# A change to a kernel

A Trainium2 kernel in raw Bass for eight cores. Each change is traced through the code before it is run; then its result is given, and at the end why.

## The inputs

From the reference program:

~~~python
kernel_name = 'mk_recurrent_d1_jaxref_1024_83c431'
def setup_inputs(seed: int = 0):
    np.random.seed(seed)
    _w = jnp.asarray
    def _L0_attn_setup():
        import jax, jax.numpy as jnp
        import numpy as np
        D_MODEL = 1024
        NHEAD = 16
        HEAD_DIM = D_MODEL // NHEAD
        WINDOW = 128
        BATCH = 2
        SEQ = 4096
        def _sliding_window_attention(q, k, v, window):
            B, H, S, D = q.shape
            W = window
            nc = S // W
            qc = q.reshape(B, H, nc, W, D)
            kb = k.reshape(B, H, nc, W, D)
            vb = v.reshape(B, H, nc, W, D)
            kprev = jnp.pad(kb, ((0, 0), (0, 0), (1, 0), (0, 0), (0, 0)))[:, :, :-1]
            vprev = jnp.pad(vb, ((0, 0), (0, 0), (1, 0), (0, 0), (0, 0)))[:, :, :-1]
            k2 = jnp.concatenate([kprev, kb], axis=3)
            v2 = jnp.concatenate([vprev, vb], axis=3)
            scores = jnp.einsum('bhcid,bhcjd->bhcij', qc, k2) / jnp.sqrt(jnp.asarray(D, dtype=q.dtype))
            i = jnp.arange(W)[:, None]
            j = jnp.arange(2 * W)[None, :]
            band = (j >= i + 1) & (j <= i + W)
            c = jnp.arange(nc)[:, None, None]
            valid = band[None] & ((c > 0) | (j[None] >= W))
            neg_inf = jnp.asarray(-jnp.inf, dtype=scores.dtype)
            scores = jnp.where(valid[None, None], scores, neg_inf)
            attn = jax.nn.softmax(scores, axis=-1)
            out = jnp.einsum('bhcij,bhcjd->bhcid', attn, v2)
            return out.reshape(B, H, S, D)
        key = jax.random.key(seed)
        kx, kq, kk, kv, ko = jax.random.split(key, 5)
        scale = 0.02
        return {'x': jax.random.normal(kx, (BATCH, SEQ, D_MODEL), dtype=jnp.float32), 'Wq': jax.random.normal(kq, (D_MODEL, D_MODEL), dtype=jnp.float32) * scale, 'Wk': jax.random.normal(kk, (D_MODEL, D_MODEL), dtype=jnp.float32) * scale, 'Wv': jax.random.normal(kv, (D_MODEL, D_MODEL), dtype=jnp.float32) * scale, 'Wo': jax.random.normal(ko, (D_MODEL, D_MODEL), dtype=jnp.float32) * scale}
    _L0_attn_in = _L0_attn_setup()
    def _L0_ffn_setup():
        import jax, jax.numpy as jnp
        import numpy as np
        INT8_MAX = 127.0
        def _absmax_scale(x, axes):
            amax = jnp.max(jnp.abs(x), axis=axes, keepdims=True)
            return jnp.maximum(amax, 1e-12) / INT8_MAX
        key = jax.random.key(seed)
        k1, k2 = jax.random.split(key)
        lhs = jax.random.normal(k1, (4, 8192, 1024), dtype=jnp.float32)
        rhs = jax.random.normal(k2, (1024, 1024), dtype=jnp.float32)
        return {'lhs': lhs, 'rhs': rhs}
    _L0_ffn_in = _L0_ffn_setup()
    _d = {
        "L0_attn_x": _L0_attn_in["x"],
        "L0_attn_Wq": _L0_attn_in["Wq"],
        "L0_attn_Wk": _L0_attn_in["Wk"],
        "L0_attn_Wv": _L0_attn_in["Wv"],
        "L0_attn_Wo": _L0_attn_in["Wo"],
        "L0_ffn_rhs": _L0_ffn_in["rhs"],
    }
    _x0 = _d["L0_attn_x"]
    _d["L0_attn_x"] = jax.random.normal(jax.random.fold_in(jax.random.key(seed), 1), (16, 2048, 1024), dtype=_x0.dtype)
    del _x0
    return _d
~~~

## The kernel

This version passes the check below. Parts that the changes do not touch are left out, as marked.

~~~python
import numpy as np
import ml_dtypes
import concourse.bass as bass
import concourse.mybir as mybir
from concourse.bass_utils import run_bass_kernel_spmd
from contextlib import ExitStack
F32 = mybir.dt.float32
BF16 = mybir.dt.bfloat16
AF = mybir.ActivationFunctionType
ALU = mybir.AluOpType
AX = mybir.AxisListType
MAGIC = 12582912.0
NC = 32
NSEQ = 16
D = 1024
VW = 16 * 65
XS, XR, QLR, VR, NSM = 4, 3, 6, 6, 6
MEAN, VAR, VE, Y0, YT, RSTD, AMAX, MX, LSH, REC, SQN, BNS = 0, 1, 2, 3, 4, 5, 6, 7, 8, 9, 10, 12
SMW = 24
C_MAGIC, C_NHALF, C_RST, C_RAM, C_RSC, C_RS = 144, 146, 148, 156, 164, 176
NPRE, NTL = 6, 4
class Tokens:
    def __init__(self, named=None):
        self.count = {}
        self.named = named if named is not None else {}
        self.emit = named is not None
    def add(self, sem, n, tag):
        c = self.count.get(sem, 0) + n
        self.count[sem] = c
        if tag is not None:
            self.named[(sem, tag)] = c
def halves(k, *idx):
    return [(k, i, h) for i in idx for h in range(2)]
def slot_gaps(c):
    s = c // 2
    x = [("KQ"[c % 2 == 0], s + 1, g) for g in range(4)]
    v, f, o = halves("V", c + 2), halves("F", c), halves("O", c - 1)
    if c == 0:
        return [[g] + halves("TR", i) for i, g in enumerate(halves("V", 4, 5))]
    if c == 1:
        return [halves("TR", 4, 5), halves("TR", 6, 7) + halves("F", 0)[:1], halves("F", 0, 1)[1:3], f[1:]]
    if c == 2:
        o0 = halves("O", 0)
        return [x[:2], x[2:] + o0[:1], o0[1:] + o[:1], o[1:] + f]
    if c == 3:
        return [x[:2], x[2:], f[:1], f[1:] + o]
    if c == NC - 2:
        return [f[:1], f[1:], o[:1], o[1:]]
    if c == NC - 1:
        return [f[:1], f[1:], o[:1] + [("TA", c, 0)], o[1:] + [("TA", c, 1)]]
    return [x[:2], x[2:] + v[:1], v[1:] + f[:1], f[1:] + o]
def pe_order():
    one = lambda gs: [("G", [g], range(8)) for g in gs]
    ks = lambda k, s: [(k, s, g) for g in range(4)]
    out = one(halves("TX", 0, 1))
    out += [("G", ks("Q", 0), range(5))] + one(halves("TX", 2)) + [("G", ks("Q", 0), range(5, 7))]
    out += one(halves("TX", 3)) + [("G", ks("Q", 0), range(7, 8))]
    out += one(ks("Q", 1)) + one(halves("TL", 0))
    out += [("G", ks("K", 0), range(8))]
    out += one(ks("K", 1)) + one(halves("TL", 1, 2))
    out += [("G", halves("V", 0, 1), range(8))] + one(halves("TX", 4) + halves("V", 2))
    out += one(halves("TX", 5) + halves("TL", 3) + halves("V", 3))
    for c in range(NC):
        for b, gap in enumerate(slot_gaps(c)):
            out.append(("S", c, b))
            if b:
                out.append(("A", c, b - 1))
            elif c:
                out.append(("A", c - 1, 3))
            out += one(gap)
    last = halves("O", NC - 1)
    out += [("A", NC - 1, 3)] + one([("TA", NC - 1, 2)])
    out += [("G", [g], range(6)) for g in last] + one([("TA", NC - 1, 3)])
    out += [("G", [g], range(6, 8)) for g in last]
    return out
def evacuator(g):
    k, i, h = g
    if k in ("TX", "TL", "TR"):
        return "av"[h == 0]
    return "v" if k in "FO" else "a"
def build():
    nc = bass.Bass("TRN2", target_bir_lowering=False)
    dram = lambda n, shp, dt, k="ExternalInput": nc.dram_tensor(n, shp, dt, kind=k).ap()
    x_h = dram("x", [NC * 128, D], F32)
    w_hs = [dram(n, [D, D], F32) for n in ("wqt", "wkt", "wvt", "wot")]
    rhst_h = dram("rhst", [D, D], F32)
    mask_h = dram("mask", [128, 256], BF16)
    ident_h = dram("ident", [128, 128], BF16)
    rs_h = dram("rs_scratch", [D], F32, "Internal")
    y_h = dram("y", [NC * 128, D], F32, "ExternalOutput")
    order = pe_order()
    groups = list(dict.fromkeys(g for o in order if o[0] == "G" for g in o[1]))
    early = [g for g in groups if g[0] in ("TX", "TL")]
    bank, before = {}, {}
    for r, gs in enumerate(([g for g in groups if g not in early], early)):
        for i, g in enumerate(gs):
            bank[g] = 4 * r + i % 4
            if i >= 4:
                before[g] = gs[i - 4]
    with ExitStack() as es:
        sb = lambda n, cols, dt: es.enter_context(nc.sbuf_tensor(n, [128, cols], dt))
# ... lines 102 to 104 left out
        xr = [sb(f"xr{i}", 1024, F32) for i in range(XR)]
# ... lines 106 to 113 left out
        ao = [sb(f"ao{i}", 1024, BF16) for i in range(2)]
        aot = [sb(f"aot{i}", 1024, BF16) for i in range(2)]
        zb, tb = sb("zz", 1024, F32), sb("tt", 1024, F32)
        zz, tt = [[t[:, h * 512:(h + 1) * 512] for h in range(2)] for t in (zb, tb)]
        gg = [sb(f"gg{i}", 1024, F32) for i in range(2)]
        rsb = sb("rsb", 1024, F32)
        mask = sb("mask_s", 256, BF16)
        ident = sb("ident_s", 128, BF16)
        sm = sb("sm", 192, F32)
        ps = lambda n, cols: es.enter_context(nc.psum_tensor(n, [128, cols], F32))
        pj = [ps(f"pj{i}", 512) for i in range(4)]
        psc = ps("psc", 1024)
        pav = [ps(f"pav{i}", 512) for i in range(2)]
        banks = [p[:] for p in pj + pav] + [psc[:, 0:512], psc[:, 512:1024]]
        names = ["t", "a", "v", "p", "lm", "li", "rsw", "rsr", "stl"]
        names += [f"w{w}{k}" for w in "qkvo" for k in range(8)]
        names += [f"lx{i}" for i in range(XS)] + [f"lr{i}" for i in range(XR)] + [f"st{i}" for i in range(XR)]
        names += [f"{n}{i}" for n in ("txn", "tql", "tao") for i in range(2)]
        names += [f"rh{i}" for i in range(7)]
        S = {n: es.enter_context(nc.semaphore("s_" + n)) for n in names}
        nc.const_aps.register(F32, MAGIC, sm[:, C_MAGIC:C_MAGIC + 1])
        block = es.enter_context(nc.Block())
        tok = [Tokens()]
        def op(fn, sem=None, tag=None, n=1):
            if tok[0].emit:
                i = fn()
                if sem is not None:
                    i.then_inc(S[sem], n)
            if sem is not None:
                tok[0].add(sem, n, tag)
        def need(eng, sem, tag):
            if tok[0].emit:
                eng.wait_ge(S[sem], tok[0].named[(sem, tag)])
        def landed(eng, sem, nth):
            if tok[0].emit:
                eng.wait_ge(S[sem], 16 * (nth + 1))
        def own(eng, sem):
            if tok[0].emit:
                eng.wait_ge(S[sem], tok[0].count[sem])
        def col(c, k, n=1):
            b = (c % NSM) * SMW + k
            return sm[:, b:b + n]
        def view(t, off, *dims):
            return bass.AP(t, off, [[t.shape[1], 128]] + [list(d) for d in dims])
        stage = [xr[0], xr[1], xr[2], gg[0], gg[1], zb, tb]
        rst_bf = [aot[0], aot[1], ao[1]]
        def emptied(eng, g):
            need(eng, evacuator(g), ("ev",) + g)
        def load_x(sync, c):
            if c >= XS:
                need(sync, "v", ("ql", c - XS))
            op(lambda: sync.dma_start(xs[c % XS][:], x_h[c * 128:(c + 1) * 128, :]), f"lx{c % XS}", c, 16)
        def load_xr(sync, c):
            if c >= XR:
                landed(sync, f"st{c % XR}", c // XR - 1)
            elif c < 3:
                need(sync, "v", ("rcast", 7))
            op(lambda: sync.dma_start(xr[c % XR][:], x_h[c * 128:(c + 1) * 128, :]), f"lr{c % XR}", c, 16)
        def t_xn(sync, c):
            need(sync, "v", ("xn", c))
            sp = c // 2 - 2
            need(sync, "t", ("V", 2 * sp + 1, 1))
            need(sync, "t", ("K", sp, 3))
            o = view(xnt[(c // 2) % 2], (c % 2) * 128, (256, 8), (1, 128))
            op(lambda: sync.dma_start_transpose(o, view(xnr[c % 2], 0, (128, 8), (1, 128))), f"txn{c % 2}", c, 16)
        def t_ql(sync, c):
            need(sync, "v", ("ql", c))
            if c >= QLR:
                need(sync, "t", ("F", c - QLR, 1))
            op(lambda: sync.dma_start_transpose(view(qlt[c % QLR], 0, (128, 8), (1, 128)),
                                                view(qlr[c % 2], 0, (128, 8), (1, 128))), f"tql{c % 2}", c, 16)
        def t_ao(sync, c):
            need(sync, "v", ("norm", c, 3))
            need(sync, "t", ("O", c - 2, 1) if c >= 2 else ("TR", 6 + c, 1))
            op(lambda: sync.dma_start_transpose(view(aot[c % 2], 0, (128, 8), (1, 128)),
                                                view(ao[c % 2], 0, (128, 8), (1, 128))), f"tao{c % 2}", c, 16)
        def store(sync, c):
            need(sync, "p", ("add", c, 1))
            op(lambda: sync.dma_start(y_h[c * 128:(c + 1) * 128, :], xr[c % XR][:]), f"st{c % XR}", c, 16)
        def store_last(sync):
            c = NC - 1
            for h, sem in enumerate((f"st{c % XR}", "stl")):
                need(sync, "pv"[h], ("add", c, h))
                op(lambda h=h: sync.dma_start(y_h[c * 128:(c + 1) * 128, h * 512:(h + 1) * 512],
                                              xr[c % XR][:, h * 512:(h + 1) * 512]), sem, c, 16)
        def load_rh(sync, i):
            if i >= 7:
                need(sync, "v", ("rcast", i - 7))
            op(lambda: sync.dma_start(stage[i % 7][:], rhst_h[i * 128:(i + 1) * 128, :]), f"rh{i % 7}", i, 16)
        def load_rs(sync):
            need(sync, "v", ("rsc", 6))
            op(lambda: sync.dma_start(bass.AP(rs_h.tensor, 0, [[1, 128], [128, 8]]), sm[:, C_RST:C_RST + 8],
                                       allow_slow_non_contiguous=True), "rsw", 0, 16)
            landed(sync, "rsw", 0)
            op(lambda: sync.dma_start(rsb[:], bass.AP(rs_h.tensor, 0, [[0, 128], [1, 1024]])), "rsr", 0, 16)
        def emit_sync(sync):
            for c in range(6):
                load_x(sync, c)
            landed(sync, "wv4", 0)
            for i in range(8):
                load_rh(sync, i)
            t_ql(sync, 4)
            t_ql(sync, 5)
            load_x(sync, 6)
            load_rs(sync)
            for c in range(NC):
                if c:
                    t_ao(sync, c - 1)
                if 2 <= c < NC - 5:
                    load_x(sync, c + 5)
                if c:
                    load_xr(sync, c - 1)
                if c >= 2:
                    store(sync, c - 2)
                if 2 <= c < NC - 4:
                    t_xn(sync, c + 4)
                    t_ql(sync, c + 4)
            load_xr(sync, NC - 1)
            store(sync, NC - 2)
            store_last(sync)
            for i in range(XR):
                landed(sync, f"st{i}", (NC - 1 - i) // XR)
            landed(sync, "stl", 0)
        def bn(v, c):
            landed(v, f"lx{c % XS}", c // XS)
            for h in range(2):
                op(lambda h=h: v.bn_stats(col(c, BNS + 6 * h, 6), xs[c % XS][:, h * 512:(h + 1) * 512]), "v")
            own(v, "v")
            op(lambda: v.bn_aggr(col(c, MEAN, 2), col(c, BNS, 12)), "v", ("bn", c))
        def ev_t(eng, g):
            k, i, h = g
            need(eng, "t", g)
            if k == "TX":
                if i >= 4:
                    need(eng, "t", ("V", 2 * (i // 2 - 2) + 1, 1))
                dst = view(xnt[(i // 2) % 2], (i % 2) * 128 + h * 1024, (256, 4), (1, 128))
            elif k == "TL":
                dst = view(qlt[i % QLR], h * 512, (128, 4), (1, 128))
            elif k == "TR":
                dst = view(qrhs, i * 128 + h * 4096, (1024, 4), (1, 128))
            else:
                dst = view(aot[i % 2], h * 256, (128, 2), (1, 128))
            n = 256 if k == "TA" else 512
            src = banks[bank[g]][:, 0:n // 2].bitcast(BF16).rearrange("p (k t) -> p k t", t=128)
            if evacuator(g) == "v":
                op(lambda: eng.tensor_copy(dst, src), "v", ("ev",) + g)
            else:
                op(lambda: eng.copy(dst, src), "a", ("ev",) + g)
        def xn(v, c):
            need(v, "p", ("rstd", c))
            if 2 <= c < NPRE + 2:
                need(v, "t", ("TX", c - 2, 1))
            elif c >= 2:
                landed(v, f"txn{c % 2}", (c - 2 - NPRE) // 2)
            op(lambda: v.tensor_scalar(xnr[c % 2][:], xs[c % XS][:], col(c, MEAN), col(c, RSTD),
                                       ALU.subtract, ALU.mult), "v", ("xn", c))
        def amax(v, c):
            need(v, "a", ("cen", c))
            op(lambda: v.reduce_max(col(c, AMAX), xs[c % XS][:], AX.X, apply_absolute_value=True), "v")
            need(v, "p", ("rstd", c))
            own(v, "v")
            op(lambda: v.tensor_scalar(col(c, MX), col(c, AMAX), col(c, RSTD), 1e-12, ALU.mult, ALU.max), "v")
            own(v, "v")
            op(lambda: v.reciprocal(col(c, REC), col(c, MX)), "v")
            op(lambda: v.tensor_scalar_mul(col(c, LSH), col(c, MX), 0.5 / 127.0), "v", ("lsh", c))
            own(v, "v")
            op(lambda: v.tensor_scalar(col(c, SQN), col(c, REC), -127.0, col(c, RSTD), ALU.mult, ALU.mult),
               "v", ("sq", c))
        def ql(v, c):
            need(v, "a", ("qp", c))
            if 2 <= c < NTL + 2:
                need(v, "t", ("TL", c - 2, 1))
            elif c >= 2:
                landed(v, f"tql{c % 2}", (c - 2 - NTL) // 2)
            op(lambda: v.tensor_scalar(qlr[c % 2][:], xs[c % XS][:], -MAGIC, None, ALU.add), "v", ("ql", c))
# ... lines 289 to 300 left out
        def norm(v, c, b):
            need(v, "t", ("A", c, b))
            if b == 0:
                if c >= 2:
                    landed(v, f"tao{c % 2}", c // 2 - 1)
                elif c == 1:
                    need(v, "t", ("TR", 5, 1))
            p = pav[b % 2]
            rc = sm[:, C_RS + 4 * (b % 2):C_RS + 4 * (b % 2) + 4]
            op(lambda: v.reciprocal(rc, view(p, 64, (66, 4))), "v")
            own(v, "v")
            op(lambda: v.tensor_tensor(view(ao[c % 2], b * 256, (64, 4), (1, 64)), view(p, 0, (66, 4), (1, 64)),
                                       bass.AP(sm, C_RS + 4 * (b % 2), [[192, 128], [1, 4], [0, 64]]), ALU.mult),
               "v", ("norm", c, b))
        def zev(v, c, h):
            need(v, "t", ("F", c, h))
            if c == 0:
                landed(v, "rsr", 0)
                need(v, "v", ("rcast", 7))
            else:
                need(v, "v", ("g", c - 1, h))
            op(lambda: v.scalar_tensor_tensor(zz[h], banks[bank["F", c, h]], col(c, LSH),
                                              rsb[:, h * 512:(h + 1) * 512], ALU.mult, ALU.mult),
               "v", ("ev", "F", c, h))
        def gate(v, c, h):
            need(v, "a", ("tanh", c, h))
            g = gg[c % 2][:, h * 512:(h + 1) * 512]
            op(lambda: v.scalar_tensor_tensor(g, g, 1.0, zz[h], ALU.add, ALU.mult), "v", ("g", c, h))
        def t1(v, c, h):
            need(v, "t", ("O", c, h))
            need(v, "v", ("g", c, h))
            if c:
                need(v, "p", ("add", c - 1, h))
            op(lambda: v.tensor_tensor(tt[h], banks[bank["O", c, h]], gg[c % 2][:, h * 512:(h + 1) * 512],
                                       ALU.mult), "v", ("ev", "O", c, h))
        def add_last(v):
            c = NC - 1
            landed(v, f"lr{c % XR}", c // XR)
            own(v, "v")
            r = xr[c % XR][:, 512:1024]
            op(lambda: v.tensor_tensor(r, tt[1], r, ALU.add), "v", ("add", c, 1))
        def rabs(v, i):
            landed(v, f"rh{i % 7}", i // 7)
            op(lambda: v.reduce_max(sm[:, C_RAM + i:C_RAM + i + 1], stage[i % 7][:], AX.X,
                                    apply_absolute_value=True), "v")
        def rscale(v, i):
            ram, rsc, rst = [sm[:, o + i:o + i + 2] for o in (C_RAM, C_RSC, C_RST)]
            own(v, "v")
            op(lambda: v.tensor_scalar(ram, ram, 1e-12, None, ALU.max), "v")
            own(v, "v")
            op(lambda: v.reciprocal(rsc, ram), "v")
            op(lambda: v.tensor_scalar_mul(rst, ram, 1.0 / 127.0), "v")
            own(v, "v")
            op(lambda: v.tensor_scalar_mul(rsc, rsc, 127.0), "v", ("rsc", i))
        def rcast(v, i):
            need(v, "a", ("rq", i))
            if i >= 3:
                need(v, "t", ("TR", i - 3, 1))
            op(lambda: v.tensor_scalar(rst_bf[i % 3][:], stage[i % 7][:], -MAGIC, None, ALU.add),
               "v", ("rcast", i))
        def evac_v(v, g):
            k, i, h = g
            if k == "F":
                zev(v, i, h)
            elif k == "O":
                t1(v, i, h)
            elif evacuator(g) == "v":
                ev_t(v, g)
        def emit_vector(v):
            op(lambda: v.memset(sm[:, C_MAGIC:C_MAGIC + 1], MAGIC), "v")
            op(lambda: v.memset(sm[:, C_NHALF:C_NHALF + 1], -0.5), "v", ("const", 0))
            for i in range(VR):
                op(lambda i=i: v.memset(view(vv[i], 64, (65, 16)), 1.0), "v", ("ones", i))
            bn(v, 0)
            bn(v, 1)
            xn(v, 0)
            xn(v, 1)
            evac_v(v, ("TX", 0, 0))
            evac_v(v, ("TX", 1, 0))
            bn(v, 2)
            amax(v, 0)
            xn(v, 2)
            bn(v, 3)
            amax(v, 1)
            xn(v, 3)
            evac_v(v, ("TX", 2, 0))
            evac_v(v, ("TX", 3, 0))
            ql(v, 0)
            amax(v, 2)
            ql(v, 1)
            amax(v, 3)
            evac_v(v, ("TL", 0, 0))
            ql(v, 2)
            bn(v, 4)
            bn(v, 5)
            xn(v, 4)
            xn(v, 5)
            amax(v, 4)
            amax(v, 5)
            evac_v(v, ("TL", 1, 0))
            evac_v(v, ("TL", 2, 0))
            ql(v, 3)
            ql(v, 4)
            rabs(v, 0)
            evac_v(v, ("TX", 4, 0))
            rabs(v, 1)
            rscale(v, 0)
            evac_v(v, ("TX", 5, 0))
            evac_v(v, ("TL", 3, 0))
            ql(v, 5)
            rabs(v, 2)
            rcast(v, 0)
            rabs(v, 3)
            rcast(v, 1)
            rscale(v, 2)
            extra = {(0, 0): [(rcast, 2)], (0, 1): [(rabs, 4), (rabs, 5), (rscale, 4), (rcast, 3)],
                     (0, 2): [(rabs, 6), (rcast, 4)], (0, 3): [(rabs, 7), (rscale, 6), (rcast, 5)],
                     (1, 0): [(rcast, 6), (evac_v, ("TR", 4, 0)), (rcast, 7)]}
            held, gates = None, []
            for c in range(NC):
                ln = 2 <= c < NC - 4
                for b, gap in enumerate(slot_gaps(c)):
# ... lines 423 to 439 left out
                    if ln and b == 1:
                        xn(v, c + 4)
                        amax(v, c + 4)
                    if ln and b == 2:
                        ql(v, c + 4)
                    todo = [g for g in gap if evacuator(g) == "v" and g != ("TR", 4, 0)]
                    if b == 3:
                        held = todo.pop()
                    for g in todo:
                        evac_v(v, g)
                        if g[0] == "F":
                            gates.append(g[1:])
# ... lines 452 to 455 left out
            add_last(v)
        def cen(a, c):
            need(a, "v", ("bn", c))
            need(a, "v", ("xn", c))
            op(lambda: a.activation(xs[c % XS][:], xs[c % XS][:], AF.Identity, scale=-1.0, bias=col(c, MEAN)),
               "a", ("cen", c))
        def qp(a, c):
            need(a, "v", ("sq", c))
            op(lambda: a.activation(xs[c % XS][:], xs[c % XS][:], AF.Copy, scale=col(c, SQN), bias=MAGIC),
               "a", ("qp", c))
        def rq(a, i):
            need(a, "v", ("rsc", i - i % 2))
            st = stage[i % 7]
            op(lambda: a.activation(st[:], st[:], AF.Copy, scale=sm[:, C_RSC + i:C_RSC + i + 1], bias=MAGIC),
               "a", ("rq", i))
        def ev_qk(a, k, s, g):
            need(a, "t", (k, s, g))
            dst = (qt if k == "Q" else kt)[s % 2]
            op(lambda: a.copy(dst[:, g * 512:(g + 1) * 512], banks[bank[k, s, g]]), "a", ("ev", k, s, g))
        def ev_v(a, c, h):
            need(a, "t", ("V", c, h))
            if h == 0 and c < VR:
                need(a, "v", ("ones", c))
            op(lambda: a.copy(view(vv[c % VR], h * 8 * 65, (65, 8), (1, 64)),
                              view(pj[bank["V", c, h]], 0, (64, 8), (1, 64))), "a", ("ev", "V", c, h))
        def ex(a, c, b):
            need(a, "t", ("S", c, b))
            if c:
                need(a, "t", ("A", c - 1, b))
            if c % NSEQ:
                o, i = ee[b][:], psc[:]
            else:
                o, i = view(ee[b], 128, (256, 4), (1, 128)), view(psc, 128, (256, 4), (1, 128))
            op(lambda: a.activation(o, i, AF.Exp, scale=0.125), "a", ("exp", c, b))
        def th(a, c, h):
            need(a, "v", ("ev", "F", c, h))
            if c >= 2:
                need(a, "v", ("ev", "O", c - 2, h))
            op(lambda: a.activation(gg[c % 2][:, h * 512:(h + 1) * 512], zz[h][:], AF.Tanh), "a", ("tanh", c, h))
        def evac_a(a, g):
            k, i, h = g
            if k in ("Q", "K"):
                ev_qk(a, *g)
            elif k == "V":
                ev_v(a, i, h)
            elif evacuator(g) == "a":
                ev_t(a, g)
        def emit_scalar(a):
            op(lambda: a.dma_start(ident[:], ident_h[:]), "li", 0, 16)
            op(lambda: a.dma_start(mask[:], mask_h[:]), "lm", 0, 16)
            op(lambda: a.preload_act_table(AF.Exp))
            need(a, "v", ("const", 0))
            evac_a(a, ("TX", 0, 1))
            cen(a, 0)
            evac_a(a, ("TX", 1, 1))
            cen(a, 1)
            qp(a, 0)
            cen(a, 2)
            evac_a(a, ("TX", 2, 1))
            qp(a, 1)
            cen(a, 3)
            evac_a(a, ("TX", 3, 1))
            for g in range(4):
                ev_qk(a, "Q", 0, g)
            qp(a, 2)
            qp(a, 3)
            for g in range(4):
                ev_qk(a, "Q", 1, g)
            evac_a(a, ("TL", 0, 1))
            cen(a, 4)
            cen(a, 5)
            for g in range(4):
                ev_qk(a, "K", 0, g)
            qp(a, 4)
            qp(a, 5)
            for g in range(4):
                ev_qk(a, "K", 1, g)
            for i in (1, 2):
                evac_a(a, ("TL", i, 1))
            for g in halves("V", 0, 1):
                evac_a(a, g)
            for g in [("TX", 4, 1)] + halves("V", 2) + [("TX", 5, 1), ("TL", 3, 1)]:
                evac_a(a, g)
            rq(a, 0)
            rq(a, 1)
            evac_a(a, ("V", 3, 0))
            rq(a, 2)
            evac_a(a, ("V", 3, 1))
            rq(a, 3)
            extra = {(0, 1): [4, 5], (0, 3): [6, 7]}
            tanhs = []
            for c in range(NC):
                ln = 2 <= c < NC - 4
                for b, gap in enumerate(slot_gaps(c)):
                    ex(a, c, b)
                    for g in tanhs:
                        th(a, *g)
                    if ln and b == 1:
                        cen(a, c + 4)
                    if ln and b == 2:
                        qp(a, c + 4)
                    for i in extra.get((c, b), []):
                        rq(a, i)
                    for g in gap:
                        evac_a(a, g)
                    tanhs = [g[1:] for g in gap if g[0] == "F"]
            for b in (2, 3):
                evac_a(a, ("TA", NC - 1, b))
        def group_steps(t, g):
            k, i, j = g
            p = banks[bank[g]]
            if k[0] == "T":
                src = {"TX": xnr, "TL": qlr, "TA": ao}.get(k)
                src, n = (src[i % 2], 4 if k != "TA" else 2) if src else (rst_bf[i % 3], 4)
                o = p[:, 0:n * 64].bitcast(BF16)
                yield [(lambda m=m: t.transpose(o[:, m * 128:(m + 1) * 128],
                                                src[:, (j * n + m) * 128:(j * n + m + 1) * 128], ident[:]))
                       for m in range(n)]
            elif k in "QK":
                w = wq if k == "Q" else wk
                for kc in range(8):
                    yield [(lambda kc=kc, m=m: t.matmul(
                        p[:, m * 256:(m + 1) * 256],
                        w[:, kc * 1024 + (2 * j + m) * 128:kc * 1024 + (2 * j + m + 1) * 128],
                        xnt[i % 2][:, kc * 256:(kc + 1) * 256],
                        start=(kc == 0 and m == 0), stop=(kc == 7), skip_group_check=True)) for m in range(2)]
            else:
                src, off, step, w = {"V": (xnt[(i // 2) % 2], (i % 2) * 128, 256, wv), "F": (qlt[i % QLR], 0, 128, qrhs),
                                     "O": (aot[i % 2], 0, 128, wo)}[k]
                for kc in range(8):
                    yield [lambda kc=kc: t.matmul(p[:], src[:, off + kc * step:off + kc * step + 128],
                                                  w[:, kc * 1024 + j * 512:kc * 1024 + (j + 1) * 512],
                                                  start=(kc == 0), stop=(kc == 7))]
        def pe_ready(t, g):
# ... lines 590 to 592 left out
            if k == "TX" and j == 0:
                if i == 0:
                    landed(t, "li", 0)
                need(t, "v", ("xn", i))
            if k == "TL" and j == 0:
                need(t, "v", ("ql", i))
            if k == "TR" and j == 0:
                need(t, "v", ("rcast", i))
            if k == "TA":
                need(t, "v", ("norm", i, j))
            chunks = [2 * i, 2 * i + 1] if k in "QK" else [i] if k == "V" else []
            for c in chunks if j == 0 else []:
                if c < NPRE:
                    for h in range(2):
# ... lines 607 to 617 left out
            if k == "O" and j == 0:
# ... lines 619 to 622 left out
                if i == 0:
                    for kc in range(8):
                        landed(t, f"wo{kc}", 0)
        def pe_groups(t, gs, ks):
            for g in gs:
                if ks[0] == 0:
# ... lines 629 to 692 left out
        def emit_tensor(t):
            for o in order:
                if o[0] == "G":
                    pe_groups(t, o[1], o[2])
                elif o[0] == "S":
                    pe_scores(t, o[1], o[2])
                else:
                    pe_av(t, o[1], o[2])
        def rstd(p, c):
            need(p, "v", ("bn", c))
            if c == 0:
                need(p, "v", ("const", 0))
            nh = sm[:, C_NHALF:C_NHALF + 1]
            op(lambda: p.tensor_scalar(col(c, VE), col(c, VAR), 1e-5, 1.0, ALU.add, ALU.mult), "p")
            own(p, "p")
            op(lambda: p.tensor_tensor(col(c, Y0), col(c, VE), nh, ALU.pow), "p")
            own(p, "p")
            op(lambda: p.tensor_tensor(col(c, YT), col(c, Y0), col(c, VE), ALU.mult), "p")
            own(p, "p")
            op(lambda: p.tensor_tensor(col(c, YT), col(c, YT), col(c, Y0), ALU.mult), "p")
            own(p, "p")
            op(lambda: p.tensor_scalar(col(c, YT), col(c, YT), -0.5, 1.5, ALU.mult, ALU.add), "p")
            own(p, "p")
            op(lambda: p.tensor_tensor(col(c, RSTD), col(c, YT), col(c, Y0), ALU.mult), "p", ("rstd", c))
        def add(p, c, h):
            need(p, "v", ("ev", "O", c, h))
            if h == 0:
                landed(p, f"lr{c % XR}", c // XR)
            r = xr[c % XR][:, h * 512:(h + 1) * 512]
            op(lambda: p.tensor_tensor(r, tt[h], r, ALU.add), "p", ("add", c, h))
        def load_w(p, w):
            t, src = (wq, wk, wv, wo)[w], w_hs[w]
            for kc in range(8):
                op(lambda kc=kc: p.dma_start(t[:, kc * 1024:(kc + 1) * 1024], src[kc * 128:(kc + 1) * 128, :]),
                   f"w{'qkvo'[w]}{kc}", 0, 16)
        def emit_gpsimd(p):
            for w in range(3):
                load_w(p, w)
                rstd(p, 2 * w)
                rstd(p, 2 * w + 1)
            landed(p, "rh4", 0)
            load_w(p, 3)
            held = None
            for c in range(2, NC):
                for b, gap in enumerate(slot_gaps(c)):
                    todo = [held] if held else []
                    held = None
                    for g in gap:
                        if g[0] == "O":
                            todo.append(g)
                    if b == 3 and gap[-1] == todo[-1]:
                        held = todo.pop()
                    if b == 0 and c < NC - 4:
                        for g in todo:
                            add(p, *g[1:])
                        rstd(p, c + 4)
                        todo = []
                    for g in todo:
                        add(p, *g[1:])
            if held:
                add(p, *held[1:])
            add(p, NC - 1, 0)
# ... lines 755 to 759 left out
        def _(sync):
            emit_sync(sync)
        @block.vector
        def _(vector):
            emit_vector(vector)
        @block.scalar
        def _(scalar):
            emit_scalar(scalar)
        @block.tensor
        def _(tensor):
            emit_tensor(tensor)
        @block.gpsimd
        def _(gpsimd):
            emit_gpsimd(gpsimd)
    return nc
_NC_CACHE = [None]
# ... lines 776 to 794 left out
~~~

## The check

Each version is built for the chip and then run in the instruction-level simulator with its race detector on. The run must end, and the outputs must be finite and agree with the reference within bounds. A version can fail by a data race, a semaphore race, a deadlock, NaN or inf, wrong values, a read of memory that it has not written, or a refusal by the build. The simulator fills memory that was never written with NaN and refuses most reads of bytes that still belong to an earlier tile.

## Change 1, to the kernel above

~~~diff
--- before.py
+++ after.py
@@ -35,10 +35,9 @@
     s = c // 2
     x = [("KQ"[c % 2 == 0], s + 1, g) for g in range(4)]
     v, f, o = halves("V", c + 2), halves("F", c), halves("O", c - 1)
-    if c == 0:
-        return [[g] + halves("TR", i) for i, g in enumerate(halves("V", 4, 5))]
-    if c == 1:
-        return [halves("TR", 4, 5), halves("TR", 6, 7) + halves("F", 0)[:1], halves("F", 0, 1)[1:3], f[1:]]
+    if c < 2:
+        v = halves("V", c + 4)
+        return [v[:1], [], v[1:], []]
     if c == 2:
         o0 = halves("O", 0)
         return [x[:2], x[2:] + o0[:1], o0[1:] + o[:1], o[1:] + f]
@@ -55,11 +54,13 @@
     out = one(halves("TX", 0, 1))
     out += [("G", ks("Q", 0), range(5))] + one(halves("TX", 2)) + [("G", ks("Q", 0), range(5, 7))]
     out += one(halves("TX", 3)) + [("G", ks("Q", 0), range(7, 8))]
-    out += one(ks("Q", 1)) + one(halves("TL", 0))
-    out += [("G", ks("K", 0), range(8))]
-    out += one(ks("K", 1)) + one(halves("TL", 1, 2))
-    out += [("G", halves("V", 0, 1), range(8))] + one(halves("TX", 4) + halves("V", 2))
-    out += one(halves("TX", 5) + halves("TL", 3) + halves("V", 3))
+    out += one(ks("Q", 1)) + one(halves("TL", 0, 1))
+    out += [("G", ks("K", 0), range(8))] + one(halves("TL", 2))
+    out += one(ks("K", 1)) + one(halves("TL", 3))
+    for h in range(2):
+        out += one(halves("TR", *range(4 * h, 4 * h + 4)) + [("RS", 0, h), ("F", 0, h), ("F", 1, h)])
+    out += [("G", halves("V", 0, 1), range(8))]
+    out += one(halves("TX", 4) + halves("V", 2) + halves("TX", 5) + halves("V", 3))
     for c in range(NC):
         for b, gap in enumerate(slot_gaps(c)):
             out.append(("S", c, b))
@@ -86,11 +87,10 @@
     rhst_h = dram("rhst", [D, D], F32)
     mask_h = dram("mask", [128, 256], BF16)
     ident_h = dram("ident", [128, 128], BF16)
-    rs_h = dram("rs_scratch", [D], F32, "Internal")
     y_h = dram("y", [NC * 128, D], F32, "ExternalOutput")
     order = pe_order()
     groups = list(dict.fromkeys(g for o in order if o[0] == "G" for g in o[1]))
-    early = [g for g in groups if g[0] in ("TX", "TL")]
+    early = [g for g in groups if g[0] in ("TX", "TL", "TR", "RS")]
     bank, before = {}, {}
     for r, gs in enumerate(([g for g in groups if g not in early], early)):
         for i, g in enumerate(gs):
@@ -118,6 +118,7 @@
         gg = [sb(f"gg{i}", 1024, F32) for i in range(2)]
         rsb = sb("rsb", 1024, F32)
         mask = sb("mask_s", 256, BF16)
+        ones = sb("ones_s", 128, F32)
         ident = sb("ident_s", 128, BF16)
         sm = sb("sm", 192, F32)
         ps = lambda n, cols: es.enter_context(nc.psum_tensor(n, [128, cols], F32))
@@ -125,7 +126,7 @@
         psc = ps("psc", 1024)
         pav = [ps(f"pav{i}", 512) for i in range(2)]
         banks = [p[:] for p in pj + pav] + [psc[:, 0:512], psc[:, 512:1024]]
-        names = ["t", "a", "v", "p", "lm", "li", "rsw", "rsr", "stl"]
+        names = ["t", "a", "v", "p", "lm", "li", "stl"]
         names += [f"w{w}{k}" for w in "qkvo" for k in range(8)]
         names += [f"lx{i}" for i in range(XS)] + [f"lr{i}" for i in range(XR)] + [f"st{i}" for i in range(XR)]
         names += [f"{n}{i}" for n in ("txn", "tql", "tao") for i in range(2)]
@@ -155,8 +156,8 @@
             return sm[:, b:b + n]
         def view(t, off, *dims):
             return bass.AP(t, off, [[t.shape[1], 128]] + [list(d) for d in dims])
-        stage = [xr[0], xr[1], xr[2], gg[0], gg[1], zb, tb]
-        rst_bf = [aot[0], aot[1], ao[1]]
+        stage = [gg[0], gg[1], zb, tb, xr[0], xr[1], xr[2], tb]
+        rst_bf = [aot[0], aot[1], ao[0], ao[1]]
         def emptied(eng, g):
             need(eng, evacuator(g), ("ev",) + g)
         def load_x(sync, c):
@@ -167,7 +168,7 @@
             if c >= XR:
                 landed(sync, f"st{c % XR}", c // XR - 1)
             elif c < 3:
-                need(sync, "v", ("rcast", 7))
+                need(sync, "p", ("rcast", 7))
             op(lambda: sync.dma_start(xr[c % XR][:], x_h[c * 128:(c + 1) * 128, :]), f"lr{c % XR}", c, 16)
         def t_xn(sync, c):
             need(sync, "v", ("xn", c))
@@ -184,7 +185,7 @@
                                                 view(qlr[c % 2], 0, (128, 8), (1, 128))), f"tql{c % 2}", c, 16)
         def t_ao(sync, c):
             need(sync, "v", ("norm", c, 3))
-            need(sync, "t", ("O", c - 2, 1) if c >= 2 else ("TR", 6 + c, 1))
+            need(sync, "t", ("O", c - 2, 1) if c >= 2 else ("TR", 4 + c, 1))
             op(lambda: sync.dma_start_transpose(view(aot[c % 2], 0, (128, 8), (1, 128)),
                                                 view(ao[c % 2], 0, (128, 8), (1, 128))), f"tao{c % 2}", c, 16)
         def store(sync, c):
@@ -197,25 +198,17 @@
                 op(lambda h=h: sync.dma_start(y_h[c * 128:(c + 1) * 128, h * 512:(h + 1) * 512],
                                               xr[c % XR][:, h * 512:(h + 1) * 512]), sem, c, 16)
         def load_rh(sync, i):
-            if i >= 7:
-                need(sync, "v", ("rcast", i - 7))
-            op(lambda: sync.dma_start(stage[i % 7][:], rhst_h[i * 128:(i + 1) * 128, :]), f"rh{i % 7}", i, 16)
-        def load_rs(sync):
-            need(sync, "v", ("rsc", 6))
-            op(lambda: sync.dma_start(bass.AP(rs_h.tensor, 0, [[1, 128], [128, 8]]), sm[:, C_RST:C_RST + 8],
-                                       allow_slow_non_contiguous=True), "rsw", 0, 16)
-            landed(sync, "rsw", 0)
-            op(lambda: sync.dma_start(rsb[:], bass.AP(rs_h.tensor, 0, [[0, 128], [1, 1024]])), "rsr", 0, 16)
+            if i == 7:
+                need(sync, "p", ("rcast", 3))
+            op(lambda: sync.dma_start(stage[i][:], rhst_h[i * 128:(i + 1) * 128, :]), f"rh{i % 7}", i, 16)
         def emit_sync(sync):
-            for c in range(6):
+            for c in range(4):
                 load_x(sync, c)
-            landed(sync, "wv4", 0)
+            landed(sync, "wk5", 0)
             for i in range(8):
                 load_rh(sync, i)
-            t_ql(sync, 4)
-            t_ql(sync, 5)
-            load_x(sync, 6)
-            load_rs(sync)
+            for c in range(4, 7):
+                load_x(sync, c)
             for c in range(NC):
                 if c:
                     t_ao(sync, c - 1)
@@ -227,6 +220,7 @@
                     store(sync, c - 2)
                 if 2 <= c < NC - 4:
                     t_xn(sync, c + 4)
+                if c < NC - 4:
                     t_ql(sync, c + 4)
             load_xr(sync, NC - 1)
             store(sync, NC - 2)
@@ -303,8 +297,6 @@
             if b == 0:
                 if c >= 2:
                     landed(v, f"tao{c % 2}", c // 2 - 1)
-                elif c == 1:
-                    need(v, "t", ("TR", 5, 1))
             p = pav[b % 2]
             rc = sm[:, C_RS + 4 * (b % 2):C_RS + 4 * (b % 2) + 4]
             op(lambda: v.reciprocal(rc, view(p, 64, (66, 4))), "v")
@@ -315,8 +307,8 @@
         def zev(v, c, h):
             need(v, "t", ("F", c, h))
             if c == 0:
-                landed(v, "rsr", 0)
-                need(v, "v", ("rcast", 7))
+                emptied(v, ("RS", 0, h))
+                need(v, "p", ("rcast", 3))
             else:
                 need(v, "v", ("g", c - 1, h))
             op(lambda: v.scalar_tensor_tensor(zz[h], banks[bank["F", c, h]], col(c, LSH),
@@ -329,8 +321,7 @@
         def t1(v, c, h):
             need(v, "t", ("O", c, h))
             need(v, "v", ("g", c, h))
-            if c:
-                need(v, "p", ("add", c - 1, h))
+            need(v, "p", ("add", c - 1, h) if c else ("rcast", 7))
             op(lambda: v.tensor_tensor(tt[h], banks[bank["O", c, h]], gg[c % 2][:, h * 512:(h + 1) * 512],
                                        ALU.mult), "v", ("ev", "O", c, h))
         def add_last(v):
@@ -341,7 +332,7 @@
             op(lambda: v.tensor_tensor(r, tt[1], r, ALU.add), "v", ("add", c, 1))
         def rabs(v, i):
             landed(v, f"rh{i % 7}", i // 7)
-            op(lambda: v.reduce_max(sm[:, C_RAM + i:C_RAM + i + 1], stage[i % 7][:], AX.X,
+            op(lambda: v.reduce_max(sm[:, C_RAM + i:C_RAM + i + 1], stage[i][:], AX.X,
                                     apply_absolute_value=True), "v")
         def rscale(v, i):
             ram, rsc, rst = [sm[:, o + i:o + i + 2] for o in (C_RAM, C_RSC, C_RST)]
@@ -352,12 +343,13 @@
             op(lambda: v.tensor_scalar_mul(rst, ram, 1.0 / 127.0), "v")
             own(v, "v")
             op(lambda: v.tensor_scalar_mul(rsc, rsc, 127.0), "v", ("rsc", i))
-        def rcast(v, i):
-            need(v, "a", ("rq", i))
-            if i >= 3:
-                need(v, "t", ("TR", i - 3, 1))
-            op(lambda: v.tensor_scalar(rst_bf[i % 3][:], stage[i % 7][:], -MAGIC, None, ALU.add),
-               "v", ("rcast", i))
+        def rdiag(v, h):
+            need(v, "v", ("rsc", 4 * h + 2))
+            if h == 0:
+                landed(v, "li", 0)
+            op(lambda: v.tensor_tensor(view(rsb, h * 512, (128, 4), (1, 128)), view(ident, 0, (0, 4), (1, 128)),
+                                       bass.AP(sm, C_RST + 4 * h, [[192, 128], [1, 4], [0, 128]]), ALU.mult),
+               "v", ("rdiag", h))
         def evac_v(v, g):
             k, i, h = g
             if k == "F":
@@ -369,6 +361,7 @@
         def emit_vector(v):
             op(lambda: v.memset(sm[:, C_MAGIC:C_MAGIC + 1], MAGIC), "v")
             op(lambda: v.memset(sm[:, C_NHALF:C_NHALF + 1], -0.5), "v", ("const", 0))
+            op(lambda: v.memset(ones[:], 1.0), "v", ("const", 1))
             for i in range(VR):
                 op(lambda i=i: v.memset(view(vv[i], 64, (65, 16)), 1.0), "v", ("ones", i))
             bn(v, 0)
@@ -378,44 +371,60 @@
             evac_v(v, ("TX", 0, 0))
             evac_v(v, ("TX", 1, 0))
             bn(v, 2)
+            bn(v, 3)
+            xn(v, 2)
+            xn(v, 3)
             amax(v, 0)
-            xn(v, 2)
-            bn(v, 3)
-            amax(v, 1)
-            xn(v, 3)
             evac_v(v, ("TX", 2, 0))
             evac_v(v, ("TX", 3, 0))
             ql(v, 0)
+            amax(v, 1)
+            ql(v, 1)
             amax(v, 2)
-            ql(v, 1)
-            amax(v, 3)
             evac_v(v, ("TL", 0, 0))
             ql(v, 2)
-            bn(v, 4)
-            bn(v, 5)
-            xn(v, 4)
-            xn(v, 5)
-            amax(v, 4)
-            amax(v, 5)
+            amax(v, 3)
             evac_v(v, ("TL", 1, 0))
+            ql(v, 3)
             evac_v(v, ("TL", 2, 0))
-            ql(v, 3)
-            ql(v, 4)
             rabs(v, 0)
-            evac_v(v, ("TX", 4, 0))
             rabs(v, 1)
             rscale(v, 0)
+            evac_v(v, ("TL", 3, 0))
+            rabs(v, 2)
+            rabs(v, 3)
+            rscale(v, 2)
+            rdiag(v, 0)
+            evac_v(v, ("TR", 0, 0))
+            evac_v(v, ("TR", 1, 0))
+            rabs(v, 4)
+            evac_v(v, ("TR", 2, 0))
+            rabs(v, 5)
+            rscale(v, 4)
+            evac_v(v, ("TR", 3, 0))
+            rabs(v, 6)
+            zev(v, 0, 0)
+            rabs(v, 7)
+            rscale(v, 6)
+            rdiag(v, 1)
+            gate(v, 0, 0)
+            zev(v, 1, 0)
+            evac_v(v, ("TR", 4, 0))
+            evac_v(v, ("TR", 5, 0))
+            gate(v, 1, 0)
+            evac_v(v, ("TR", 6, 0))
+            evac_v(v, ("TR", 7, 0))
+            bn(v, 4)
+            zev(v, 0, 1)
+            xn(v, 4)
+            gate(v, 0, 1)
+            zev(v, 1, 1)
+            bn(v, 5)
+            xn(v, 5)
+            gate(v, 1, 1)
+            evac_v(v, ("TX", 4, 0))
             evac_v(v, ("TX", 5, 0))
-            evac_v(v, ("TL", 3, 0))
-            ql(v, 5)
-            rabs(v, 2)
-            rcast(v, 0)
-            rabs(v, 3)
-            rcast(v, 1)
-            rscale(v, 2)
-            extra = {(0, 0): [(rcast, 2)], (0, 1): [(rabs, 4), (rabs, 5), (rscale, 4), (rcast, 3)],
-                     (0, 2): [(rabs, 6), (rcast, 4)], (0, 3): [(rabs, 7), (rscale, 6), (rcast, 5)],
-                     (1, 0): [(rcast, 6), (evac_v, ("TR", 4, 0)), (rcast, 7)]}
+            extra = {(0, 1): [(amax, 4)], (0, 3): [(ql, 4)], (1, 1): [(amax, 5)], (1, 3): [(ql, 5)]}
             held, gates = None, []
             for c in range(NC):
                 ln = 2 <= c < NC - 4
@@ -442,8 +451,8 @@
                         amax(v, c + 4)
                     if ln and b == 2:
                         ql(v, c + 4)
-                    todo = [g for g in gap if evacuator(g) == "v" and g != ("TR", 4, 0)]
-                    if b == 3:
+                    todo = [g for g in gap if evacuator(g) == "v"]
+                    if b == 3 and todo:
                         held = todo.pop()
                     for g in todo:
                         evac_v(v, g)
@@ -465,7 +474,7 @@
                "a", ("qp", c))
         def rq(a, i):
             need(a, "v", ("rsc", i - i % 2))
-            st = stage[i % 7]
+            st = stage[i]
             op(lambda: a.activation(st[:], st[:], AF.Copy, scale=sm[:, C_RSC + i:C_RSC + i + 1], bias=MAGIC),
                "a", ("rq", i))
         def ev_qk(a, k, s, g):
@@ -498,6 +507,9 @@
                 ev_qk(a, *g)
             elif k == "V":
                 ev_v(a, i, h)
+            elif k == "RS":
+                need(a, "t", g)
+                op(lambda: a.copy(rsb[:, h * 512:(h + 1) * 512], banks[bank[g]]), "a", ("ev",) + g)
             elif evacuator(g) == "a":
                 ev_t(a, g)
         def emit_scalar(a):
@@ -509,40 +521,53 @@
             cen(a, 0)
             evac_a(a, ("TX", 1, 1))
             cen(a, 1)
+            cen(a, 2)
             qp(a, 0)
-            cen(a, 2)
+            cen(a, 3)
             evac_a(a, ("TX", 2, 1))
             qp(a, 1)
-            cen(a, 3)
             evac_a(a, ("TX", 3, 1))
             for g in range(4):
                 ev_qk(a, "Q", 0, g)
             qp(a, 2)
-            qp(a, 3)
             for g in range(4):
                 ev_qk(a, "Q", 1, g)
             evac_a(a, ("TL", 0, 1))
-            cen(a, 4)
-            cen(a, 5)
+            qp(a, 3)
+            evac_a(a, ("TL", 1, 1))
             for g in range(4):
                 ev_qk(a, "K", 0, g)
-            qp(a, 4)
-            qp(a, 5)
+            evac_a(a, ("TL", 2, 1))
             for g in range(4):
                 ev_qk(a, "K", 1, g)
-            for i in (1, 2):
-                evac_a(a, ("TL", i, 1))
-            for g in halves("V", 0, 1):
-                evac_a(a, g)
-            for g in [("TX", 4, 1)] + halves("V", 2) + [("TX", 5, 1), ("TL", 3, 1)]:
-                evac_a(a, g)
             rq(a, 0)
             rq(a, 1)
-            evac_a(a, ("V", 3, 0))
+            evac_a(a, ("TL", 3, 1))
             rq(a, 2)
-            evac_a(a, ("V", 3, 1))
             rq(a, 3)
-            extra = {(0, 1): [4, 5], (0, 3): [6, 7]}
+            for i in range(3):
+                evac_a(a, ("TR", i, 1))
+            rq(a, 4)
+            evac_a(a, ("TR", 3, 1))
+            evac_a(a, ("RS", 0, 0))
+            rq(a, 5)
+            th(a, 0, 0)
+            rq(a, 6)
+            rq(a, 7)
+            th(a, 1, 0)
+            for i in range(4, 8):
+                evac_a(a, ("TR", i, 1))
+            evac_a(a, ("RS", 0, 1))
+            th(a, 0, 1)
+            cen(a, 4)
+            th(a, 1, 1)
+            cen(a, 5)
+            for g in halves("V", 0, 1) + [("TX", 4, 1)] + halves("V", 2) + [("TX", 5, 1)]:
+                evac_a(a, g)
+            qp(a, 4)
+            for g in halves("V", 3):
+                evac_a(a, g)
+            extra = {(1, 1): 5}
             tanhs = []
             for c in range(NC):
                 ln = 2 <= c < NC - 4
@@ -554,8 +579,8 @@
                         cen(a, c + 4)
                     if ln and b == 2:
                         qp(a, c + 4)
-                    for i in extra.get((c, b), []):
-                        rq(a, i)
+                    if (c, b) in extra:
+                        qp(a, extra[c, b])
                     for g in gap:
                         evac_a(a, g)
                     tanhs = [g[1:] for g in gap if g[0] == "F"]
@@ -564,9 +589,11 @@
         def group_steps(t, g):
             k, i, j = g
             p = banks[bank[g]]
-            if k[0] == "T":
+            if k == "RS":
+                yield [lambda: t.matmul(p, ones[:], rsb[:, j * 512:(j + 1) * 512], start=True, stop=True)]
+            elif k[0] == "T":
                 src = {"TX": xnr, "TL": qlr, "TA": ao}.get(k)
-                src, n = (src[i % 2], 4 if k != "TA" else 2) if src else (rst_bf[i % 3], 4)
+                src, n = (src[i % 2], 4 if k != "TA" else 2) if src else (rst_bf[i % 4], 4)
                 o = p[:, 0:n * 64].bitcast(BF16)
                 yield [(lambda m=m: t.transpose(o[:, m * 128:(m + 1) * 128],
                                                 src[:, (j * n + m) * 128:(j * n + m + 1) * 128], ident[:]))
@@ -597,7 +624,9 @@
             if k == "TL" and j == 0:
                 need(t, "v", ("ql", i))
             if k == "TR" and j == 0:
-                need(t, "v", ("rcast", i))
+                need(t, "p", ("rcast", i))
+            if k == "RS":
+                need(t, "v", ("rdiag", j))
             if k == "TA":
                 need(t, "v", ("norm", i, j))
             chunks = [2 * i, 2 * i + 1] if k in "QK" else [i] if k == "V" else []
@@ -720,18 +749,37 @@
                 landed(p, f"lr{c % XR}", c // XR)
             r = xr[c % XR][:, h * 512:(h + 1) * 512]
             op(lambda: p.tensor_tensor(r, tt[h], r, ALU.add), "p", ("add", c, h))
-        def load_w(p, w):
+        def rcast(p, i):
+            need(p, "a", ("rq", i))
+            if i >= 4:
+                need(p, "t", ("TR", i - 4, 1))
+            op(lambda: p.tensor_scalar(rst_bf[i % 4][:], stage[i][:], -MAGIC, 1.0, ALU.add, ALU.mult),
+               "p", ("rcast", i))
+        def load_w(p, w, rows):
             t, src = (wq, wk, wv, wo)[w], w_hs[w]
-            for kc in range(8):
+            for kc in rows:
                 op(lambda kc=kc: p.dma_start(t[:, kc * 1024:(kc + 1) * 1024], src[kc * 128:(kc + 1) * 128, :]),
                    f"w{'qkvo'[w]}{kc}", 0, 16)
         def emit_gpsimd(p):
-            for w in range(3):
-                load_w(p, w)
-                rstd(p, 2 * w)
-                rstd(p, 2 * w + 1)
-            landed(p, "rh4", 0)
-            load_w(p, 3)
+            load_w(p, 0, range(4))
+            rstd(p, 0)
+            rstd(p, 1)
+            load_w(p, 0, range(4, 8))
+            load_w(p, 1, range(3))
+            rstd(p, 2)
+            rstd(p, 3)
+            load_w(p, 1, range(3, 8))
+            rcast(p, 0)
+            rcast(p, 1)
+            load_w(p, 2, range(4))
+            rcast(p, 2)
+            rcast(p, 3)
+            load_w(p, 2, range(4, 8))
+            for i in range(4, 8):
+                rcast(p, i)
+            rstd(p, 4)
+            rstd(p, 5)
+            load_w(p, 3, range(8))
             held = None
             for c in range(2, NC):
                 for b, gap in enumerate(slot_gaps(c)):
~~~

### Trace

1. Hunks in order.
- `slot_gaps`: c<2 now gives `[v[:1], [], v[1:], []]`, V4 and V5 only.
- `pe_order`: TL, TR, new RS, F0 and F1 move before the slot loop.
- DRAM `rs_h` goes; TR and RS join `early` (banks 4-7).
- SBUF `ones` is added (512 bytes per partition); semaphores rsw and rsr go.
- `stage` is reordered, with tb at 3 and 7; `rst_bf` becomes four buffers.
- `load_xr`, `t_ao`, `load_rh`, `emit_sync`, `norm`, `zev`, `t1`: waits change; `load_rs` goes.
- `rcast` moves to gpsimd; `rdiag` is added on vector.
- `emit_vector`, `emit_scalar`: preludes reordered, `extra` tables changed; an RS evacuation is added.
- `group_steps`, `pe_ready`: RS matmul, TR waits on p. `emit_gpsimd`: loads split, rcasts interleaved.

2. Banks. The late list is Q0, Q1, K0, K1 (16 groups), then F(0,0), F(1,0), F(0,1), F(1,1) at 16-19 in banks 0-3, V0 from 20. The early list is TX0-3 (0-7), TL0-3 (8-15), TR0-3 (16-23), RS0 (24), TR4-7 (25-32), RS1 (33), TX4 (34, 35), TX5 (36, 37). The last users are TX4 in banks 6 and 7 and TX5 in banks 4 and 5. How S(0,0) and A(0,0) wait for those evacuations is in `pe_scores` and `pe_av`, left out. The four-back chain itself is built from the lists, so it follows the new order.

3. Staging. Does `load_rh(7)` overwrite tb while chunk 3 is read? It follows `need(sync, "p", ("rcast", 3))`, the last reader. rh0 is reused by i=7, and rcast 3 depends on rq 3, rsc 2 and so on rabs 0, which waited for the first 16; the second wait is 32. `zev(0,h)` writes zb = stage[2] and the tanh writes gg = stage[0], stage[1]; both follow `need(v, "p", ("rcast", 3))`. The first t1 waits for rcast 7 before tb, and `load_xr` for c<3 waits for rcast 7 before xr. These are closed by those waits.

4. `rst_bf`. Chunk i uses slot i%4, and rcast i>=4 waits for ("TR", i-4, 1). aot[0] is last read by TR4 and aot[1] by TR5, and `t_ao` waits for ("TR", 4+c, 1). ao[0] is read by TR2 and TR6, ao[1] by TR3 and TR7; norm lost its TR5 wait, but its `need(v, "t", ("A", c, b))` follows every TR. The Trainium skill's TensorE page says matmuls start and complete in program order, so that wait covers them.

5. RS operands. `rdiag` writes rsb[p, h*512+k*128+t] = ident[p,t]*rst[p,4h+k]. ones.T @ rsb half sums over p and yields rst[t,4h+k] at column (4h+k)*128+t, the scale of that output column on every partition. Both operands are F32, and 512 fp32 columns fill one bank. `ones` is memset on v ahead of `rdiag`, and PE waits for `("rdiag", j)`. The a copy into rsb follows the matmul's t count; zev follows `emptied(v, ("RS", 0, h))`. The bytes are written before each read.

6. Pool rcast: SBUF in and out, no PSUM. Order on p: wk rows, rcast 0 and 1, wv 0-3, rcast 2 and 3, wv 4-7, rcast 4-7, rstd 4 and 5. load_rh waits for wk5, issued before rcast 0. No cycle there.

7. Prelude by hand, first trips. a: cen 0, 1, 2; cen 2 needs xn 2, which v issues before amax 0; then qp 0 needs sq 0 from amax 0, which needs cen 0 only. qp 1: v evacuates TX2, TX3, does ql 0, amax 1; PE reaches TX3 without a's qp 1. qp 2 needs amax 2, after ql 1; qp 3 needs amax 3, after TL0's evacuation and ql 2, both available. rq 0 needs rsc 0, after TL2's evacuation. All advance.

8. Middle of the prelude. rq 4 needs rsc 4, after rabs 5 (xr1 loaded unconditionally). zev(0,0) needs F(0,0), the RS copy and rcast 3. rabs 7 needs load 7, after rcast 3. rq 6 needs rsc 6, issued by v after zev(0,0) and before gate(0,0). th(1,0) needs zev(1,0), after gate(0,0) and th(0,0). The waits of F on TR evacuations are in left-out lines of `pe_ready`; if F(0,0) waits for all eight TRs it would precede TR4 on PE, but that is not shown and is not counted.

9. End of the prelude. v: bn 4, zev(0,1), xn 4, gate(0,1), zev(1,1), bn 5, xn 5, gate(1,1), then the TX4 and TX5 halves. a: th(0,1), cen 4, th(1,1), cen 5, V0, V1, TX4, V2, TX5. x4 arrives after ql 0, rstd 4 after rcast 7. cen 4 needs bn 4 and xn 4. These meet.

10. The next line on a is `qp(a, 4)`, before `for g in halves("V", 3)` and before the slot loop. It holds `need(a, "v", ("sq", c))`, so a stops until v finishes amax 4. Where is amax 4? The old prelude had `amax(v, 4)` and `amax(v, 5)` on v; the new prelude has neither. The only place left is `extra = {(0, 1): [(amax, 4)], ...}`, run in the vector loop at slot (0,1). Can v reach slot (0,1) without anything from a's loop?

11. Slot (0,0) on v runs first. Its body is partly left out (lines 423 to 439, and `msk`). The printed parts give this much: `mask` is loaded, ee is written by a's `ex`, and neither emit_scalar nor emit_gpsimd applies a mask, so the masking of exp(c,b) belongs to v's slot body. It needs ("exp", 0, 0), which a issues as `ex(a, 0, 0)`, the first line of its loop, behind qp 4. Then v at slot (0,0) waits for exp(0,0), a waits for sq 4, and sq 4 sits on v after slot (0,0). No other engine increments either count: a cycle.

12. Does an escape exist? Only a vector slot that masks one slot later, after its extras, would let amax 4 through. PE issues A(0,0) right after S(0,1), which fits masking in the slot of the exp. The symmetric case is safe: qp 5 is in a's table at (1,1) behind ex(1,1), and amax 5 is at (1,1) on v. qp 4 has no such entry at (0,1), which leaves it a slot ahead of its producer. The left-out order is the one uncertainty.

13. Remaining places. `held` stays None for c<2 through `if b == 3 and todo`. ql 4 at (0,3) and ql 5 at (1,3) follow their qp in intent, and t_ql 4 is now issued at c=0. gpsimd adds start at c=2, with O0 and O1 in the gaps of c=2 as before.

14. Weighing: buffer reuse and the scale broadcast close by named waits. The one fault found is the cycle a: qp 4, v: amax 4 in slot (0,1), v: slot (0,0) on exp(0,0), a: ex behind qp 4. It would occur on every schedule, since both queues wait in order. The forecast is a hang, resting on the inferred masking in slot (0,0).

Verdict before the run: it deadlocks (chance of passing: 13 in 100).

### Result

The version deadlocked.

~~~text
DeadlockException: Deadlock detected!
simulate(): machine quiescent with 5 timeline(s) still parked — deadlock:
  Core 0: DVE waits for ACT, ACT waits for DVE.
  Core 0: DVE is stuck at I-745 (EventSemaphore, just before kernel.py:294): s_a (Sem101) is 64 and must be >= 68. ACT I-2821 (Activation, kernel.py:473) would add 1, but comes 1 instruction after I-2820, where ACT is stuck; 415 more instructions would add to it.
  Core 0: ACT is stuck at I-2820 (EventSemaphore, just before kernel.py:473): s_v (Sem102) is 109 and must be >= 118. DVE I-747 (TensorTensor, kernel.py:294) would add 1, but comes 2 instructions after I-745, where DVE is stuck; 840 more instructions would add to it.
  Core 0: SP is stuck at I-66 (EventSemaphore, just before kernel.py:184): s_v (Sem102) is 109 and must be >= 125. DVE I-747 (TensorTensor, kernel.py:294) would add 1, but comes 2 instructions after I-745, where DVE is stuck; 840 more instructions would add to it.
  Core 0: PE is stuck at I-4521 (EventSemaphore, just before kernel.py:693): s_a (Sem101) is 64 and must be >= 68. ACT I-2821 (Activation, kernel.py:473) would add 1, but comes 1 instruction after I-2820, where ACT is stuck; 415 more instructions would add to it.
  Core 0: PL is stuck at I-10763 (EventSemaphore, just before kernel.py:735): s_v (Sem102) is 109 and must be >= 149. DVE I-747 (TensorTensor, kernel.py:294) would add 1, but comes 2 instructions after I-745, where DVE is stuck; 840 more instructions would add to it.
~~~

## Trying a fix

Steps 10 to 12 found it. ACT at 109 of 118 is `qp(a, 4)` waiting for sq 4; DVE at 64 of 68 waits for exp(0,0), behind qp 4, V(3,0) and V(3,1). Moving qp 4 to slot (0,1) matches amax 4, as slot (1,1) does for 5.

~~~diff
--- before.py
+++ after.py
@@ -565,8 +565,7 @@
             for g in halves("V", 0, 1) + [("TX", 4, 1)] + halves("V", 2) + [("TX", 5, 1)]:
                 evac_a(a, g)
-            qp(a, 4)
             for g in halves("V", 3):
                 evac_a(a, g)
-            extra = {(1, 1): 5}
+            extra = {(0, 1): 4, (1, 1): 5}
             tanhs = []
             for c in range(NC):
~~~

ACT now issues ex(0,0) and ex(0,1) before it waits for sq 4, so DVE can pass slot (0,0) and reach amax 4; ql 4 at (0,3) still follows qp 4. The named counts are recomputed and no space changes. The stuck queues had already passed the prelude. Later slots never ran, so a race or wrong value in left-out waits could still show, but the printed chains close. Chance of passing: 84 in 100.

The patched version passed the check.

The pass confirms that the cycle is gone with `qp(a, 4)` behind `ex(a, 0, 1)`; the patched version was not run on a chip. The patch cures the fault. It gives up only qp 4's place in the scalar prelude. The forecast's "The stuck queues had already passed the prelude" is false for ACT, which stood at the prelude's `qp(a, 4)`, with both V3 copies still to come. The printed code shows no other place to mend.

## Why change 1 failed

The rule comes from the code: `need(a, "v", ("sq", c))` in `qp` waits for the last of the five vector operations of `amax`, so ACT must already have issued whatever the vector queue needs ahead of that `amax`. In the first kernel, amax 4 in the vector prelude protected the same call. A chip would hang too: in-order queues with unsatisfiable semaphore waits, a cause the Trainium skill's page on debugging hangs lists.

The trace in hindsight. Step 10 decided it, by finding `amax(v, 4)` gone from the prelude, and step 11 closed the cycle through `ex(a, 0, 0)`; both hold. Step 1 is loose in one item: the TL groups already stood before the slot loop, and TL1 to TL3 only move earlier there. Step 11 inferred from left-out lines that vector masks in slot (0,0), and step 12 named that order as the one doubt. The message settles that vector waits there for exp(0,0) ahead of amax 4; that the operation behind the wait is the masking stays likely. Steps 2 and 8 also leaned on unseen `pe_scores`, `pe_av` and `pe_ready` lines. The failing run got past F(0,0), so step 8's doubt about F waiting on all eight TRs is settled for progress. The bank waits of step 2 stay unseen; the patched version passed with them.

To carry over. When a producer is moved from an engine's prelude into a later loop slot, check that every consumer on another in-order engine sits behind those operations of its own queue that the producer's queue waits for, directly or through another engine, ahead of the producer.
